# A change to a kernel

A Trainium2 kernel in raw Bass. Each change is traced through the code before it is run; then its result is given, and at the end why.

## The inputs

From the reference program:

~~~python
kernel_name = 'mk_vit_tower_postln_d1_tok_img256_r4_62a9c7'
~~~

The reference program's inputs, by name, type and shape:

~~~text
x: float32 [4, 3, 224, 224]
L0_tok_ln1_g: float32 [192]
L0_tok_ln1_b: float32 [192]
L0_tok_W1: float32 [192, 64]
L0_tok_b1: float32 [64]
L0_tok_ln2_g: float32 [64]
L0_tok_ln2_b: float32 [64]
L0_tok_Wp1: float32 [64, 64]
L0_tok_bp1: float32 [64]
L0_tok_lnp_g: float32 [64]
L0_tok_lnp_b: float32 [64]
L0_tok_Wp2: float32 [64, 64]
L0_tok_bp2: float32 [64]
L0_ffn_gate_w: float32 [64, 8]
L0_ffn_gate_b: float32 [8]
L0_ffn_w1: float32 [8, 64, 256]
L0_ffn_b1: float32 [8, 256]
L0_ffn_w2: float32 [8, 256, 64]
L0_ffn_b2: float32 [8, 64]
~~~

## The kernel

This version passes the check below. Parts that the changes do not touch are left out, as marked.

~~~python
from contextlib import ExitStack
import numpy as np
import concourse.bass as bass
from concourse import mybir
F32 = mybir.dt.float32
F16 = mybir.dt.float16
U32 = mybir.dt.uint32
I32 = mybir.dt.int32
ACT = mybir.ActivationFunctionType
ALU = mybir.AluOpType
AX = mybir.AxisListType
B, CH, IMG, PATCH = 4, 3, 224, 8
HP = IMG // PATCH
ROWS = B * HP
W = HP
D = 64
# ... lines 17 to 19 left out
GW = 4
NB = W // GW
BLK = GW * ROWS
T = ROWS * W
COPIES = 3
E = 8
F = 256
FC = F // 128
CAP = -(-5 * COPIES * T // (4 * E))
KT_FULL = W - GW
KT_REST = T - KT_FULL * 128
KT = KT_FULL + 1
SHARE = 128 - ROWS
NPAIR = KT_FULL // 2 + 1
LAST = NPAIR - 1
ROUND_BLOCKS = [range(0, 5), range(5, NB)]
NR = len(ROUND_BLOCKS)
PARTS = [slice(r.start * GW, r.stop * GW) for r in ROUND_BLOCKS]
RTOK = [len(r) * BLK for r in ROUND_BLOCKS]
RTILES = [(n + E * 127) // 128 for n in RTOK]
RTILE0 = [sum(RTILES[:r]) for r in range(NR)]
NTILE = sum(RTILES)
STRIDE = [-(-n // 128) * 128 for n in RTOK]
RECORD = 66
FILL = 35
FILLS = [-(-(E * STRIDE[r] + 128 * RTILES[r]) // (128 * FILL)) for r in range(NR)]
SROWS = [n * 128 * FILL for n in FILLS]
NOWHERE = 1 << 20
# ... lines 48 to 63 stand in the diff
INF_AS = 10000.0
SPLIT = 256.0
WTOP = 8192.0
KEYS = [slice(0, 64), slice(64, 128)]
G8 = [slice(w, min(w + 2 * GW, W)) for w in range(0, W, 2 * GW)]
# ... lines 69 to 78 left out
                        ("tiles", max(RTILES)), ("strict", ROWS)):
# ... lines 80 to 124 left out
    put("tiles", np.arange(max(RTILES))[None])
# ... lines 126 to 129 left out
def vit_layer(nc, packed, x, w1, w2, b2, out, records, results):
    with ExitStack() as ctx:
        def sb(name, shape, dt=F32):
            return ctx.enter_context(nc.sbuf_tensor(name, shape, dt))
        def sem(name):
            return ctx.enter_context(nc.semaphore(name))
# ... lines 136 to 143 left out
        ones_col = sb("ones_col", [128, 1])
# ... lines 145 to 162 left out
        ew1h = sb("ew1h", [128, E, F], F16)
        ew1l = sb("ew1l", [128, E, F], F16)
        ew2 = sb("ew2", [128, E * FC, D])
        eb1s = sb("eb1s", [128, E * FC])
# ... lines 167 to 181 left out
        KHL = sb("KHL", [128, KT * 128], F16)
# ... lines 183 to 189 left out
        NE = 4
        ex = sb("ex", [128, NE, 2, BLK])
# ... lines 192 to 197 left out
        att = sb("att", [128, BLK])
        xcol = sb("xcol", [D, BLK])
        ident16 = sb("ident16", [128, 128], F16)
        ones_b2 = sb("ones_b2", [PIECES, 128], BF16)
        ones_sq = sb("ones_sq", [ROWS, ROWS])
        record = sb("record", [ROWS, W, RECORD])
# ... lines 204 to 211 stand in the diff
        incl = sb("incl", [ROWS, 2, E, GW])
        cum = sb("cum", [ROWS, NB, E])
# ... lines 214 to 218 left out
        tab_i = sb("tab_i", [1, 2, E], I32)
        tab_t = sb("tab_t", [1, 2, max(RTILES), E])
        tab_k = sb("tab_k", [1, 4, max(RTILES)])
        tab_e = sb("tab_e", [1, NTILE], I32)
        tab_s = sb("tab_s", [1, NTILE], I32)
        lg = sb("lg", [ROWS, 4, GW, E])
        hot = sb("hot", [ROWS, GW, E])
        ones_run = sb("ones_run", [ROWS, E * W])
        ps_small = sb("ps_small", [ROWS, 12, GW])
# ... lines 228 to 234 stand in the diff
        ok_all, od_all, y_all = outcomes[:, 0], outcomes[:, 1], outcomes[:, 2]
        fin_ok, fin_big = part(0, W, D), part(W * D, W, D)
        fin_t, fin_s = V[0:ROWS], h_all
# ... lines 238 to 244 stand in the diff
        o_all = big[0:ROWS].rearrange("p (c w d) -> p c w d", c=COPIES, d=D)
# ... lines 246 to 254 stand in the diff
        pA = pM[0:ROWS, 0:GW * D].rearrange("p (w d) -> p w d", d=D)
        pDen = pM[0:ROWS, GW * D:GW * D + GW]
        pSum = pS[0:ROWS, 3, 2 * D2:2 * D2 + W]
        pDot = pS[0:ROWS, 3, 2 * D2 + W:2 * D2 + 2 * W]
        pTurn = pR[0:TURN, 3, 320:320 + ROWS]
# ... lines 260 to 262 left out
        ld_pack, ld_rest, ld_w1, ld_w2, ld_v = (sem(n) for n in ("ld_pack", "ld_rest", "ld_w1", "ld_w2", "ld_v"))
# ... lines 264 to 279 left out
        s_wscale = sem("s_wscale")
        s_whigh, s_wlow = sem("s_whigh"), sem("s_wlow")
# ... lines 282 to 307 left out
        s_exp = sem("s_exp")
# ... lines 309 to 311 left out
        s_att = sem("s_att")
# ... lines 313 to 324 left out
        s_slot = sem("s_slot")
        s_count = sem("s_count")
        s_tab = sem("s_tab")
        s_ids = sem("s_ids")
        s_id16 = sem("s_id16")
# ... lines 330 to 336 stand in the diff
        sc_y = [sem(f"sc_y{r}") for r in range(NR)]
        ld_y = [sem(f"ld_y{r}") for r in range(NR)]
# ... lines 339 to 371 left out
        def _(sp):
            load_images(sp, (0, 1))
            wait_images(sp, range(CH))
            sp.dma_start(pk[:, EARLY:], packed[:, EARLY:]).then_inc(ld_rest, 16)
            for half in range(2):
                sp.dma_start(ew1[half * D:(half + 1) * D], w1.rearrange("e d f -> d e f")).then_inc(ld_w1, 16)
            sp.dma_start(ew2[:], w2.rearrange("e (c p) d -> p (e c) d", p=128)).then_inc(ld_w2, 16)
            sp.dma_start(b2r[:, 0], b2).then_inc(ld_b2, 16)
            sp.wait_ge(s_f, 1)
            share_values(sp)
            sp.wait_ge(zeroed, 9)
            blank = xtile[:, 0:FILL].rearrange("p n k -> p (n k)")
            for r in range(NR):
                rows_of = records[r].rearrange("(n p k) d -> n p (k d)", p=128, k=FILL)
                for n in range(FILLS[r]):
                    sp.dma_start(rows_of[n], blank).then_inc(s_fill, 16)
# ... lines 388 to 403 stand in the diff
                sp.dma_start(y_all[:, q].rearrange("p w d -> p (w d)"),
                             results[r].rearrange("(p w) d -> p (w d)", p=ROWS)).then_inc(ld_y[r], 16)
            for n in range(NR):
                for c in range(COPIES):
                    sp.wait_ge(s_out, n * COPIES + c + 1)
                    for b in (0, 1):
                        store(sp, n, c, b)
            sp.wait_ge(st_out, 16 * len(PARTS) * COPIES * B)
        @block.gpsimd
        def _(pool):
            nc.gpsimd.memset(half_neg[:], -0.5).then_inc(zeroed, 1)
            nc.gpsimd.memset(ones_col[:], 1.0).then_inc(zeroed, 1)
# ... lines 416 to 419 left out
            nc.gpsimd.memset(cum[:, 0], 0.0).then_inc(zeroed, 1)
            nc.gpsimd.memset(xtile[:, 0:FILL], 0.0).then_inc(zeroed, 1)
            pool.wait_ge(zeroed, 8)
            nc.gpsimd.memset(xtile[:, 0:FILL, D:D + 1].bitcast(I32), NOWHERE).then_inc(zeroed, 1)
# ... lines 424 to 432 left out
            def keys(g):
                for n, (half, src) in enumerate([(slice(0, D), QH), (slice(D, D2), QL)]):
# ... lines 435 to 437 left out
                    if g:
                        tiles = KHL[half, GW * (g - 1) * 128:GW * g * 128].rearrange("p (w r) -> p w r", w=GW)
                        nc.gpsimd.tensor_copy(tiles[:, :, 0:ROWS], f).then_inc(s_khl, 1)
                        continue
                    tiles = KHL[half, 0:KT_FULL * 128].rearrange("p (k w r) -> p k w r", w=GW, r=128)
                    chunks = f[:, :, 0:KT_FULL // GW * SHARE].rearrange("p w (k r) -> p k w r", r=SHARE)
                    nc.gpsimd.tensor_copy(tiles[:, :, :, ROWS:128], chunks).then_inc(s_khl, 1)
# ... lines 445 to 450 left out
            pool.wait_ge(s_khl, 4 + 2 * (NB - 1))
            pool.wait_ge(s_wmax_in, 1)
            nc.gpsimd.partition_all_reduce(wmax[:, 1:2], wmax[:, 0:1], 128,
                                           bass.bass_isa.ReduceOp.max).then_inc(s_wmax, 1)
# ... lines 455 to 483 left out
            def scatter_rows(j):
                r = 0 if j in ROUND_BLOCKS[0] else 1
                pool.wait_ge(s_slot, j + 1)
                pool.wait_ge(s_lo, j + 1)
                pool.wait_ge(s_hi, j + 1)
                pool.wait_ge(s_wt, j + 1)
                if j == 0:
                    pool.wait_ge(s_fill, 16 * sum(FILLS))
                    pool.wait_ge(s_ids, 1)
                for w in range(j * GW, (j + 1) * GW):
                    nc.gpsimd.indirect_dma_start(
                        records[r], bass.IndirectOffsetOnAxis(slot[:, w:w + 1].bitcast(U32), 0), record[:, w], None,
                        bounds_check=SROWS[r] - 1, oob_is_err=False).then_inc(sc_row[r], 16)
            def scatter_results(t):
# ... lines 498 to 517 stand in the diff
                scatter_results(t)
        @block.scalar
        def _(act):
            act.dma_start(pk[:, 0:EARLY], packed[:, 0:EARLY]).then_inc(ld_pack, 16)
            load_images(act, (2, 3))
            def copy_patches(c, g):
# ... lines 524 to 527 left out
                nc.scalar.copy(xt[:, g, 0:n], pS[:, g, 0:n]).then_inc(s_trc, 1)
            def copy_tokens(g):
                act.wait_ge(s_mm, (CH - 1) * NG + g + 1)
                n = (G8[g].stop - G8[g].start) // 2 * ROWS
                nc.scalar.copy(ucols[:, g * BLK:g * BLK + n], pR[:, g, 0:n]).then_inc(s_u, 1)
                if g >= 2:
                    act.wait_ge(s_ssq, g - 1)
                nc.scalar.square(usq[:, g % 2, 0:n], pR[:, g, 0:n]).then_inc(s_u, 1)
# ... lines 536 to 538 left out
            def silu(g):
# ... lines 540 to 543 left out
                nc.scalar.activation(zc[:, g % 2, 0:n], pS[:, g, 0:n], ACT.Identity,
                                     bias=packed_at("bp"), scale=packed_at("gp")).then_inc(s_zc, 1)
                act.wait_ge(s_zc, 2 * g + 1)
                nc.scalar.activation(th[:, g % 2, 0:n], zc[:, g % 2, 0:n], ACT.Tanh, scale=0.5).then_inc(s_zc, 1)
# ... lines 548 to 552 left out
            def copy_f(g):
                act.wait_ge(s_ft, g + 1)
                kind, k = F_BANK[g]
                nc.scalar.copy(QH[:, g * BLK:(g + 1) * BLK], banks[kind][:, k, 0:BLK]).then_inc(s_ftc, 1)
            for c in range(CH):
                wait_images(act, [c])
                for g in (0, 1):
                    order_patches(nc.scalar.copy, c, g).then_inc(s_oa, 1)
# ... lines 561 to 567 left out
            nc.scalar.copy(r2t[:], pTurn).then_inc(s_r2c, 1)
# ... lines 569 to 577 left out
            def weight_high(k):
                if k == 0:
                    act.wait_ge(s_wscale, 1)
                nc.scalar.activation(ew1h[:, 2 * k:2 * k + 2], ew1[:, 2 * k:2 * k + 2], ACT.Identity,
                                     scale=wmax[:, 4:5]).then_inc(s_whigh, 1)
            def take_values(j):
                act.wait_ge(s_av, NPAIR * (j + 1))
                if j:
                    act.wait_ge(s_pnum, j)
                nc.scalar.copy(att[:], pAV).then_inc(s_att, 1)
            def exponentials(j):
                for p in range(NPAIR):
                    g = j * NPAIR + p
                    act.wait_ge(s_S, g + 1)
                    if g >= NE:
# ... lines 593 to 614 stand in the diff
                    nc.scalar.activation(h2_all[:, j * GW + w], pt[:, 2, w], ACT.Copy,
                                         scale=ps_small[:, 5, w:w + 1]).then_inc(s_h2, 1)
                act.wait_ge(s_h2, GW * (j + 1))
                blk = slice(j * GW, (j + 1) * GW)
                nc.scalar.activation(halves[:, blk, 0:D], h2_all[:, blk], ACT.Copy, scale=SPLIT).then_inc(s_hi, 1)
            def dropped_rows(j):
                act.wait_ge(s_drop, 3 * j + 3)
                for w in range(GW):
                    nc.scalar.activation(od_all[:, j * GW + w], h2_all[:, j * GW + w], ACT.Copy,
                                         scale=od_small[:, 2, w:w + 1]).then_inc(s_od, 1)
            def copy_columns(j):
                act.wait_ge(s_h2t, j + 1)
                nc.scalar.copy(xcol[:], pM[0:D, 0:BLK]).then_inc(s_xh, 1)
            def gate_exp(j):
                act.wait_ge(s_lm, j + 1)
                nc.scalar.activation(lg[:, 3], lg[:, 2], ACT.Exp).then_inc(s_pe, 1)
# ... lines 631 to 683 stand in the diff
            for r in range(NR):
                square_final(r)
            for n in range(NR):
# ... lines 687 to 691 left out
        def _(pe):
            MM = pe.matmul
# ... lines 694 to 703 left out
            MM(pR[:, 1, 1:2], packed_at("centre"), b1c[:, 0:1], start=True, stop=True).then_inc(s_b1c, 1)
# ... lines 705 to 715 left out
            def project(c, g):
                pe.wait_ge(s_trc, c * NG + g + 1)
                n = len(pairs_of(g)) * ROWS
                MM(pR[:, g, 0:n], w1c[:, c], xt[:, g, 0:n], start=(c == 0), stop=(c == CH - 1)).then_inc(s_mm, 1)
# ... lines 720 to 763 left out
            MM(pR[0:ROWS, 3, 0:1], b_sq[:], ones_col[0:D], start=True, stop=True).then_inc(s_ew, 1)
# ... lines 765 to 789 left out
            for g in range(NB):
                turn_f(g)
            def tile_values(n):
                return V[:, GW + n] if n < KT_FULL else V[0:KT_REST, W]
# ... lines 794 to 800 stand in the diff
                        pe.wait_ge(s_ftc, 4 + p // 2)
                        pe.wait_ge(s_ql, 4 + p // 2)
# ... lines 803 to 809 stand in the diff
                    for r in halves_:
                        i = MM(o[r], KHL[:, k0 + r.start:k0 + r.stop], QL[:, j * BLK:(j + 1) * BLK],
                               start=False, stop=True)
                i.then_inc(s_S, 1)
            def values(g):
                j, p = divmod(g, NPAIR)
                pe.wait_ge(s_exp, g + 1)
                if p == 0:
                    if j:
                        pe.wait_ge(s_att, j)
                    else:
                        pe.wait_ge(ld_v, 16 * (KT_FULL // GW + GW))
                        pe.wait_ge(s_ftc, NB)
                        pe.wait_ge(s_ql, NB)
# ... lines 824 to 827 left out
                else:
                    i = MM(pR[0:D, 0, 0:BLK], tile_values(2 * p), ex[0:KT_REST, g % NE, 0],
                           start=False, stop=True)
                i.then_inc(s_av, 1)
            def post_sums(j):
# ... lines 833 to 839 stand in the diff
                    q = slice(w * ROWS, (w + 1) * ROWS)
                    MM(pDen[:, w:w + 1], esum[:, j % 2, 0, q], ones_col[:], start=True, stop=True)
                for w in range(GW):
                    q = slice(w * ROWS, (w + 1) * ROWS)
                    i = MM(pA[:, w], att[:, q], packed_at("stack"), start=True, stop=True)
                i.then_inc(s_pnum, 1)
            def post_cols(j):
# ... lines 847 to 854 stand in the diff
            def post_gate(j):
                pe.wait_ge(s_xh, j + 1)
                for w in range(GW):
                    i = MM(pLog[:, w], xcol[:, w * ROWS:(w + 1) * ROWS], packed_at("gate_w", D), start=True, stop=True)
                i.then_inc(s_log, 1)
            def positions(j, blended):
                r = 0 if j in ROUND_BLOCKS[0] else 1
                pe.wait_ge(s_hot, j + 1)
                if blended:
                    pe.wait_ge(s_pt, j + 2)
                first = j == ROUND_BLOCKS[r][0]
                i = MM(pPos, packed_at("strict", ROWS), incl[:, j % 2, :, GW - 1], start=True, stop=first)
                if not first:
# ... lines 868 to 910 stand in the diff
            pe.wait_ge(ld_rest, 16)
            pe.wait_ge(zeroed, 6)
# ... lines 913 to 968 stand in the diff
            class Steps:
# ... lines 970 to 1023 left out
            V_.tensor_copy(ident16[:], ident).then_inc(s_id16, 1)
# ... lines 1025 to 1052 left out
            def take_second(g):
# ... lines 1054 to 1056 left out
                V_.tensor_tensor(ta[:, w], tc[:, w], rows_of(pR, g), ALU.add).then_inc(s_p, 1)
# ... lines 1058 to 1148 left out
            def weight_low(k):
                dve.wait_ge(s_whigh, k + 1)
                V_.scalar_tensor_tensor(ew1l[:, 2 * k:2 * k + 2].rearrange("p e f -> p (e f)"),
                                       ew1[:, 2 * k:2 * k + 2].rearrange("p e f -> p (e f)"), wmax[:, 4:5],
                                       ew1h[:, 2 * k:2 * k + 2].rearrange("p e f -> p (e f)"),
                                       ALU.mult, ALU.subtract).then_inc(s_wlow, 1)
# ... lines 1155 to 1179 left out
            def last_length_root():
                dve.wait_ge(s_proot_in, 2 * NB - 1)
                inverse_root(ps_small[:, 1], ps_small[:, 2], root_s[:])
                dve.sem_inc(s_proot, 1)
            def last_norm_root():
                dve.wait_ge(s_proot_in, 2 * NB)
                dve.wait_ge(s_drop, 3 * (NB - 1))
                inverse_root(ps_small[:, 4], ps_small[:, 5], root_s[:])
                dve.sem_inc(s_proot, 1)
            def last_dropped():
# ... lines 1190 to 1192 left out
                dve.wait_ge(s_od, GW * (NB - 1))
                inverse_root(od_small[:, 1], od_small[:, 2], root_s[:])
                dve.sem_inc(s_drop, 3)
            def post_low(j):
                blk = slice(j * GW, (j + 1) * GW)
                dve.wait_ge(s_hi, j + 1)
                V_.scalar_tensor_tensor(halves[:, blk, D:D2], h2_all[:, blk], SPLIT, halves[:, blk, 0:D],
                                       ALU.mult, ALU.subtract).then_inc(s_lo, 1)
            def post_route(j):
                dve.wait_ge(s_log, j + 1)
                step(V_.tensor_tensor(lg[:, 0], pLog, rows(packed_at("gate_b", ROWS), GW), ALU.add))
                step(V_.tensor_reduce(ps_small[:, 8], lg[:, 0], AX.X, ALU.max))
                V_.tensor_tensor(lg[:, 2], lg[:, 0], bc(ps_small[:, 8], E), ALU.subtract).then_inc(s_lm, 1)
                step(V_.tensor_tensor(lg[:, 1], lg[:, 0], bc(ps_small[:, 8], E), ALU.is_ge))
                step(V_.tensor_tensor(lg[:, 0], lg[:, 1], rows(packed_at("ramp", ROWS), GW), ALU.mult))
                step(V_.tensor_reduce(ps_small[:, 9], lg[:, 0], AX.X, ALU.max))
                blk = slice(j * GW, (j + 1) * GW)
                step(V_.tensor_tensor(ohe[:, :, blk].rearrange("p e w -> p w e"), lg[:, 0], bc(ps_small[:, 9], E),
                                     ALU.is_equal))
                step(V_.tensor_copy(hot[:], ohe[:, :, blk]))
                V_.tensor_tensor_scan(incl[:, j % 2].rearrange("p e w -> p (e w)"), packed_at("reset", ROWS),
                                     hot[:].rearrange("p e w -> p (e w)"), 0.0, ALU.mult, ALU.add).then_inc(s_hot, 1)
            def post_weight(j):
                dve.wait_ge(s_pe, j + 1)
                step(V_.tensor_reduce(ps_small[:, 10], lg[:, 3], AX.X, ALU.add))
                step(V_.reciprocal(ps_small[:, 11], ps_small[:, 10]))
                blk = slice(j * GW, (j + 1) * GW)
                V_.tensor_scalar(record[:, blk, D + 1:D + 2], ps_small[:, 11].unsqueeze(2), wmax[0:ROWS, 6:7], None,
                                ALU.mult).then_inc(s_wt, 1)
            def post_slots(j):
                r = 0 if j in ROUND_BLOCKS[0] else 1
                blk = slice(j * GW, (j + 1) * GW)
                dve.wait_ge(s_hot, j + 1)
                count = incl[:, j % 2, :, GW - 1]
                if j == ROUND_BLOCKS[r][0]:
                    step(V_.tensor_copy(cum[:, j], count))
                else:
                    step(V_.tensor_tensor(cum[:, j], cum[:, j - 1], count, ALU.add))
                dve.wait_ge(s_pos, j + 1)
                step(V_.tensor_tensor(slot_base[:], pPos, packed_at("offset", ROWS)[:, r * E:(r + 1) * E], ALU.add))
                step(V_.tensor_tensor(slot_at[:, 0], incl[:, j % 2], bc(slot_base[:], GW), ALU.add))
# ... lines 1234 to 1244 stand in the diff
                ge, part_ = tab_t[:, 0, 0:n], tab_t[:, 1, 0:n]
                step(V_.tensor_tensor(ge, tab_n[:, 1].unsqueeze(1).broadcast_to([1, n, E]), bc(tiles, E), ALU.is_le))
                step(V_.tensor_reduce(tab_k[:, 0, 0:n], ge, AX.X, ALU.add))
                step(V_.tensor_tensor(part_, ge, tab_n[:, 0].unsqueeze(1).broadcast_to([1, n, E]), ALU.mult))
                step(V_.tensor_reduce(tab_k[:, 1, 0:n], part_, AX.X, ALU.add))
                step(V_.tensor_tensor(tab_k[:, 2, 0:n], tiles, tab_k[:, 1, 0:n], ALU.subtract))
                step(V_.scalar_tensor_tensor(tab_k[:, 3, 0:n], tab_k[:, 0, 0:n], float(k), tab_k[:, 2, 0:n],
                                            ALU.mult, ALU.add))
                step(V_.tensor_scalar(tab_s[:, at:at + n], tab_k[:, 3, 0:n], 128.0, None, ALU.mult))
                V_.tensor_scalar(tab_e[:, at:at + n], tab_k[:, 0, 0:n], float(E - 1), None, ALU.min).then_inc(s_tab, 1)
            def sums(j):
                total = esum[:, j % 2]
                for p in range(NPAIR):
                    g = j * NPAIR + p
                    dve.wait_ge(s_exp, g + 1)
# ... lines 1260 to 1271 left out
                    if j == 0:
# ... lines 1273 to 1275 left out
                            part_max(p - 1)
                        if p == 11:
# ... lines 1278 to 1304 stand in the diff
            def rank_counts():
                step(V_.tensor_reduce(rk_small[:, 0], ohe[:], AX.X, ALU.add))
# ... lines 1307 to 1352 left out
                step(V_.tensor_tensor(ok_all[:, q], fin_big[:, q], bc(fin_small[:, 2, q]), ALU.mult))
            def choose(r, c):
# ... lines 1355 to 1414 stand in the diff
            final_finite(1)
# ... lines 1416 to 1423 left out
def kernel(**inputs):
# ... lines 1425 to 1433 left out
    records = [nc.dram_tensor(f"records{r}", (SROWS[r], RECORD), F32, kind="Internal").ap() for r in range(NR)]
    results = [nc.dram_tensor(f"results{r}", (RTOK[r], D), F32, kind="Internal").ap() for r in range(NR)]
# ... lines 1436 to 1438 left out
~~~

## The check

Each version is built for the chip and then run in the instruction-level simulator with its race detector on. The run must end, and the outputs must be finite and agree with the reference within bounds. A version can fail by a data race, a semaphore race, a deadlock, NaN or inf, wrong values, a read of memory that it has not written, or a refusal by the build. The simulator fills memory that was never written with NaN and refuses most reads of bytes that still belong to an earlier tile. The race detector takes semaphore waits and drains, with what follows from them, as order. Queue order serves between TensorE's matmuls and transposes, except in the row-tile case below; on another engine it does not order a compute instruction's write after an earlier compute instruction's read, whatever the distance. It also counts as data races, when nothing orders them, two engines on one PSUM bank and 32-partition quadrant, reads included; two matmuls from different row tiles of one tiling mode into one bank and quadrant; and two Pool instructions in which different Q7 cores both read or both write the same 16 partitions, the cores being counted from each operand's start partition. A wait on an engine's compute instruction covers its earlier compute instructions. Most reads of SBUF or PSUM bytes last written under another tensor's name are refused, padding included.

## Change 1, to the kernel above

~~~diff
--- before.py
+++ after.py
@@ -48,16 +48,22 @@
 PAIRS = NB * NPAIR
 PIECES = 3
 BF16 = mybir.dt.bfloat16
-LOADS = 5
+LAST_BLOCK = NB - 1
+FIRST_TURN = 9
+NEAR = NPAIR * LAST_BLOCK + 6
 def tile_round(t):
     return max(r for r in range(NR) if t >= RTILE0[r])
-def load_groups():
-    groups = []
+def tile_pairs():
+    pairs = []
     for r in range(NR):
-        for t in range(RTILE0[r], RTILE0[r] + RTILES[r], LOADS):
-            groups.append(range(t, min(t + LOADS, RTILE0[r] + RTILES[r])))
-    return groups
-TILE_GROUPS = load_groups()
+        end = RTILE0[r] + RTILES[r]
+        for t in range(RTILE0[r], end, 2):
+            pairs.append(range(t, min(t + 2, end)))
+    return pairs
+TP = tile_pairs()
+TURNED = NPAIR - FIRST_TURN
+SECOND = next(n for n, tiles in enumerate(TP) if tiles[0] == RTILE0[1])
+IN_TABLE = "the table's own arithmetic keeps every entry inside its tensor"
 EPS = 1e-5
 NORM_EPS = 1e-12
 BIG = 3.4028234663852886e38
@@ -204,8 +210,8 @@
         halves = record[:].rearrange("p w k -> p (w k)").bitcast(F16).rearrange("p (w k) -> p w k", k=2 * RECORD)
         xtile = sb("xtile", [128, NTILE, RECORD])
         x16 = xtile[:].rearrange("p t k -> p (t k)").bitcast(F16).rearrange("p (t k) -> p t k", k=2 * RECORD)
-        xh = sb("xh", [128, 3, 128], F16)
-        hm = sb("hm", [128, 3, FC, 128])
+        xh = sb("xh", [128, 3, 2 * 128], F16)
+        hm = sb("hm", [128, 3, 2, FC, 128])
         b2r = sb("b2r", [1, PIECES, E * D])
         b2_of = sb("b2_of", [1, PIECES, E * D], BF16)
         b2p = sb("b2p", [PIECES, E, D], BF16)
@@ -228,7 +234,6 @@
         h2_all = sb("h2_all", [ROWS, W, D])
         pt = part(14 * GW * D, 4, GW, D)
         fin_small = sb("fin_small", [ROWS, 4, W])
-        ytile = ex[:].rearrange("p n k t -> p (n k t)")[:, 0:NTILE * D].rearrange("p (t d) -> p t d", d=D)
         root_s = sb("root_s", [ROWS, GW])
         od_small = sb("od_small", [ROWS, 3, GW])
         outcomes = img[:].rearrange("p q w r -> p (q w r)").rearrange("p (k w d) -> p k w d", k=3, d=D)
@@ -238,7 +243,7 @@
         weight = sb("weight", [ROWS, GW])
         ohe = sb("ohe", [ROWS, E, W])
         pre = sb("pre", [ROWS, E, W])
-        rk = sb("rk", [ROWS, 3, E, W])
+        rk = ex[0:ROWS].rearrange("p n k t -> p (n k t)")[:, 0:3 * E * W].rearrange("p (n e w) -> p n e w", n=3, e=E)
         rk_small = sb("rk_small", [ROWS, 4, E])
         kept = sb("kept", [ROWS, COPIES, W])
         rkw = sb("rkw", [ROWS, 3, W])
@@ -246,9 +251,15 @@
         pS = ctx.enter_context(nc.psum_tensor("pS", [128, 4, 512], F32))
         pR = ctx.enter_context(nc.psum_tensor("pR", [128, 4, 512], F32))
         pAV = pR[:, 0, 0:BLK]
-        pY = [pR[:, 1, 0:D], pR[:, 2, 0:D], pS[:, 2, 0:D]]
-        pX = [pS[:, 3, 0:64].bitcast(F16), pR[:, 0, 0:64].bitcast(F16)]
         pair_banks = [pS[:, 0:2], pS[:, 2:4], pR[:, 1:3]]
+        def scores_at(g):
+            return pair_banks[g % 3 if g < NEAR else (g - NEAR) % 2]
+        def turned_at(n):
+            return (pR[:, 2] if n < TURNED else pS[:, 2 + n % 2])[:, 0:128].bitcast(F16)
+        def hidden_at(n):
+            return pR[:, 1] if n < TURNED - 1 else pS[:, n % 2]
+        def outputs_at(n):
+            return pR[:, 2, 128:128 + 2 * D] if n < TURNED - 2 else pR[:, 1 + n % 2, 0:2 * D]
         pPos = pR[0:ROWS, 3, 480:480 + E]
         pCnt = pR[0:1, 3, 496:496 + E]
         pM = pR[:, 3, :]
@@ -330,7 +341,7 @@
         s_fill = sem("s_fill")
         s_b2, ld_b2, ld_b2p = sem("s_b2"), sem("ld_b2"), sem("ld_b2p")
         sc_row = [sem(f"sc_row{r}") for r in range(NR)]
-        ld_x = [sem(f"ld_x{g}") for g in range(len(TILE_GROUPS))]
+        ld_x = [sem(f"ld_x{n}") for n in range(len(TP))]
         s_T, s_xt = sem("s_T"), sem("s_xt")
         s_H, s_relu = sem("s_H"), sem("s_relu")
         s_Y, s_yv = sem("s_Y"), sem("s_yv")
@@ -388,16 +399,18 @@
             sp.wait_ge(s_b2, 5)
             for k in range(PIECES):
                 sp.dma_start(b2p[k:k + 1].rearrange("p e d -> p (e d)"), b2_of[:, k]).then_inc(ld_b2p, 16)
-            for g, tiles in enumerate(TILE_GROUPS):
+            for n, tiles in enumerate(TP):
                 r = tile_round(tiles[0])
                 if tiles[0] == RTILE0[r]:
                     sp.wait_ge(s_tab, r + 1)
                     sp.wait_ge(sc_row[r], 16 * GW * len(ROUND_BLOCKS[r]))
                     if r == 0:
                         sp.wait_ge(s_fill, 16 * sum(FILLS))
-                for t in tiles:
-                    start = sp.value_load(tab_s[0:1, t:t + 1], min_val=0, max_val=SROWS[r] - 128)
-                    sp.dma_start(xtile[:, t], records[r][bass.ds(start, 128)]).then_inc(ld_x[g], 16)
+                _, starts = nc.values_load_multi_w_load_instructions(
+                    tab_s[0:1, tiles.start:tiles.stop], engines=(mybir.EngineType.SP,), min_val=0,
+                    max_val=SROWS[r] - 128, skip_runtime_bounds_check_because=IN_TABLE)
+                for t, start in zip(tiles, starts):
+                    sp.dma_start(xtile[:, t], records[r][bass.ds(start, 128)]).then_inc(ld_x[n], 16)
             for r in range(NR):
                 sp.wait_ge(sc_y[r], 16 * RTILES[r])
                 q = PARTS[r]
@@ -498,20 +511,22 @@
                 r = tile_round(t)
                 pool.wait_ge(s_yv, t + 1)
                 nc.gpsimd.indirect_dma_start(
-                    results[r], bass.IndirectOffsetOnAxis(xtile[:, t, D:D + 1].bitcast(U32), 0), ytile[:, t], None,
+                    results[r], bass.IndirectOffsetOnAxis(xtile[:, t, D:D + 1].bitcast(U32), 0), xtile[:, t, 0:D], None,
                     bounds_check=RTOK[r] - 1, oob_is_err=False).then_inc(sc_y[r], 16)
             split_bias()
             last = NB - 1
             for j in range(last):
+                if j == last - 1:
+                    scatter_rows(j - 1)
                 length_root(j)
                 norm_root(j)
-                if j:
+                if 0 < j < last - 1:
                     scatter_rows(j - 1)
                 dropped(j)
-            for t in range(4):
+            for t in range(2):
                 scatter_results(t)
             scatter_rows(last - 1)
-            for t in range(4, 14):
+            for t in range(2, 14):
                 scatter_results(t)
             scatter_rows(last)
             for t in range(14, NTILE):
@@ -593,22 +608,26 @@
                         act.wait_ge(s_av, g + 1 - NE)
                         act.wait_ge(s_es, g + 1 - NE)
                     if p < LAST:
-                        o, i = ex[:, g % NE], pair_banks[g % 3][:, :, 0:BLK]
+                        o, i = ex[:, g % NE], scores_at(g)[:, :, 0:BLK]
                     else:
-                        o, i = ex[0:KT_REST, g % NE, 0], pair_banks[g % 3][0:KT_REST, 0, 0:BLK]
+                        o, i = ex[0:KT_REST, g % NE, 0], scores_at(g)[0:KT_REST, 0, 0:BLK]
                     nc.scalar.activation(o, i, ACT.Exp, scale=1.0 / (SPLIT * SPLIT)).then_inc(s_exp, 1)
                     if j == 1 and p in (3, 5, 7, 8):
                         weight_high((3, 5, 7, 8).index(p))
                     if j and p == 0:
                         take_values(j - 1)
-                    if j > 1 and p == 2:
+                    if j > 1 and p == (0 if j == LAST_BLOCK else 2):
                         gate_exp(j - 2)
                     if j > 1 and p == 5:
                         dropped_rows(j - 2)
                     if j and p == 9:
                         h2_rows(j - 1)
-                    if j and p == LAST:
+                    if j and p == (LAST - 1 if j == LAST_BLOCK else LAST):
                         copy_columns(j - 1)
+                    if j == LAST_BLOCK and p >= FIRST_TURN:
+                        if p >= FIRST_TURN + 2:
+                            relus(p - FIRST_TURN - 2)
+                        take_columns(p - FIRST_TURN)
             def h2_rows(j):
                 act.wait_ge(s_proot, 2 * j + 2)
                 for w in range(GW):
@@ -631,53 +650,66 @@
             def keep_dropped(n, c):
                 act.wait_ge(s_od, PARTS[n].stop)
                 nc.scalar.copy(o_all[:, c, PARTS[n]], od_all[:, PARTS[n]]).then_inc(s_oc, 1)
-            def tile_expert(t):
-                if t == RTILE0[tile_round(t)]:
-                    act.wait_ge(s_tab, tile_round(t) + 1)
-                return act.value_load(tab_e[0:1, t:t + 1], min_val=0, max_val=E - 1)
-            def take_columns(t):
-                act.wait_ge(s_T, t + 1)
-                if t >= 3:
-                    act.wait_ge(s_H, t - 2)
-                nc.scalar.copy(xh[:, t % 3], pX[t % 2]).then_inc(s_xt, 1)
-            def relus(t, e):
-                act.wait_ge(s_H, t + 1)
-                if t >= 3:
-                    act.wait_ge(s_Y, t - 2)
-                for k in range(FC):
-                    nc.scalar.activation(hm[:, t % 3, k], pS[:, t % 2, k * 128:(k + 1) * 128], ACT.Relu,
-                                         bias=eb1s[:].rearrange("p (e k) -> p e k", k=FC)[:, bass.ds(e, 1), k]
-                                         ).then_inc(s_relu, 1)
+            def take_columns(n):
+                act.wait_ge(s_T, n + 1)
+                if n < TURNED and n >= 2:
+                    act.wait_ge(s_Y, n - 1)
+                if n >= 3:
+                    act.wait_ge(s_H, n - 2)
+                k = 128 * len(TP[n])
+                nc.scalar.copy(xh[:, n % 3, 0:k], turned_at(n)[:, 0:k]).then_inc(s_xt, 1)
+            def relus(n):
+                tiles = TP[n]
+                if tiles[0] == RTILE0[tile_round(tiles[0])]:
+                    act.wait_ge(s_tab, tile_round(tiles[0]) + 1)
+                _, of = nc.values_load_multi_w_load_instructions(
+                    tab_e[0:1, tiles.start:tiles.stop], engines=(mybir.EngineType.Activation,), min_val=0, max_val=E - 1,
+                    skip_runtime_bounds_check_because=IN_TABLE)
+                act.wait_ge(s_H, n + 1)
+                if n >= 3:
+                    act.wait_ge(s_Y, n - 2)
+                for q, e in enumerate(of):
+                    for k in range(FC):
+                        o = hidden_at(n)[:, (q * FC + k) * 128:(q * FC + k + 1) * 128]
+                        nc.scalar.activation(hm[:, n % 3, q, k], o, ACT.Relu,
+                                             bias=eb1s[:].rearrange("p (e k) -> p e k", k=FC)[:, bass.ds(e, 1), k]
+                                             ).then_inc(s_relu, 1)
+            def take_pair(n):
+                act.wait_ge(s_Y, n + 1)
+                for q, t in enumerate(TP[n]):
+                    nc.scalar.activation(xtile[:, t, 0:D], outputs_at(n)[:, q * D:(q + 1) * D], ACT.Copy,
+                                         scale=xtile[:, t, D + 1:D + 2]).then_inc(s_yv, 1)
             for j in range(NB):
                 exponentials(j)
             last = NB - 1
             take_values(last)
-            act.wait_ge(s_wscale, 1)
-            take_columns(0)
-            e = tile_expert(0)
-            take_columns(1)
-            for t in range(NTILE):
-                relus(t, e)
-                if t + 2 < NTILE:
-                    take_columns(t + 2)
-                if t + 1 < NTILE:
-                    e = tile_expert(t + 1)
-                if t == 1:
-                    gate_exp(last - 1)
-                if t == 3:
+            gate_exp(last - 1)
+            take_columns(TURNED)
+            relus(TURNED - 2)
+            for n in range(TURNED - 1, len(TP)):
+                relus(n)
+                if n == 8:
+                    copy_columns(last)
+                if n != SECOND:
+                    take_pair(n - 1)
+                if n == SECOND - 1:
+                    take_pair(n)
+                    take_columns(n + 1)
+                if n + 2 < len(TP) and n + 2 != SECOND:
+                    take_columns(n + 2)
+                if n == 3:
                     dropped_rows(last - 1)
-                if t == 7:
+                if n == 7:
                     h2_rows(last)
-                if t == 9:
-                    copy_columns(last)
-                if t == 12:
+                if n == 9:
                     gate_exp(last)
-                if t == 14:
+                if n == 12:
                     dropped_rows(last)
-                if t in (18, 20, 22):
-                    keep_dropped(0, (t - 18) // 2)
-                if t in (24, 26, 28):
-                    keep_dropped(1, (t - 24) // 2)
+                if n in (14, 15, 16):
+                    keep_dropped(0, n - 14)
+                if n in (17, 18, 19):
+                    keep_dropped(1, n - 17)
+            take_pair(len(TP) - 1)
             def square_final(r):
                 act.wait_ge(s_fc, r + 1)
                 nc.scalar.square(fin_ok[:, PARTS[r]], fin_big[:, PARTS[r]]).then_inc(s_fsq, 1)
@@ -794,7 +826,7 @@
             def scores(g):
                 j, p = divmod(g, NPAIR)
                 if g >= 3:
-                    pe.wait_ge(s_exp, g - 2)
+                    pe.wait_ge(s_exp, g - 2 if g < NEAR + 2 else g - 1)
                 if j == 0:
                     pe.wait_ge(s_khl, 4 + 2 * (1 + (2 * p + 1) // GW) if p < LAST else 4)
                     if p in (0, 2):
@@ -803,7 +835,7 @@
                 tiles = 2 if p < LAST else 1
                 for t in range(tiles):
                     k0 = (2 * p + t) * 128
-                    o = pair_banks[g % 3][:, t, 0:BLK]
+                    o = scores_at(g)[:, t, 0:BLK]
                     halves_ = KEYS if p < LAST else KEYS[:1]
                     for r in halves_:
                         MM(o[r], KHL[:, k0 + r.start:k0 + r.stop], QH[:, j * BLK:(j + 1) * BLK], start=True, stop=False)
@@ -833,7 +865,7 @@
                 pe.wait_ge(s_den, j + 1)
                 pe.wait_ge(s_att, j + 1)
                 if j > 1:
-                    pe.wait_ge(s_slot, j - 1)
+                    pe.wait_ge(s_slot, j if j >= LAST_BLOCK - 1 else j - 1)
                 if j:
                     pe.wait_ge(s_lm, j)
                 for w in range(GW):
@@ -847,8 +879,6 @@
                 pe.wait_ge(s_h2, GW * (j + 1))
                 if j:
                     pe.wait_ge(s_slot, j)
-                if j == NB - 2:
-                    pe.wait_ge(s_tab, 1)
                 for w in range(GW):
                     i = pe.transpose(pM[0:D, w * ROWS:(w + 1) * ROWS], h2_all[:, j * GW + w], ident[0:ROWS, 0:ROWS])
                 i.then_inc(s_h2t, 1)
@@ -868,43 +898,58 @@
                     i = MM(pPos, ones_sq[:], cum[:, j - 1], start=False, stop=True)
                 i.then_inc(s_pos, 1)
             def round_counts(r):
-                pe.wait_ge(s_slot, ROUND_BLOCKS[r][-1] + 1)
-                MM(pCnt, ones_col[0:ROWS], cum[:, ROUND_BLOCKS[r][-1]], start=True, stop=True).then_inc(s_count, 1)
-            def tile_expert(t):
-                if t == RTILE0[tile_round(t)]:
-                    pe.wait_ge(s_tab, tile_round(t) + 1)
-                return pe.value_load(tab_e[0:1, t:t + 1], min_val=0, max_val=E - 1)
-            def turn_tile(t):
-                for g, tiles in enumerate(TILE_GROUPS):
-                    if t == tiles[0]:
-                        pe.wait_ge(ld_x[g], 16 * len(tiles))
-                if t >= 2:
-                    pe.wait_ge(s_xt, t - 1)
-                pe.transpose(pX[t % 2], x16[:, t, 0:128], ident16[:]).then_inc(s_T, 1)
-            def hidden(t, e):
-                pe.wait_ge(s_xt, t + 1)
-                if t >= 2:
-                    pe.wait_ge(s_relu, FC * (t - 1))
-                for k in range(FC):
-                    o, q = pS[:, t % 2, k * 128:(k + 1) * 128], slice(k * 128, (k + 1) * 128)
-                    MM(o, ew1h[:, bass.ds(e, 1), q].rearrange("p a f -> p (a f)"), xh[:, t % 3], start=True, stop=False)
-                    i = MM(o, ew1l[:, bass.ds(e, 1), q].rearrange("p a f -> p (a f)"), xh[:, t % 3],
-                           start=False, stop=True)
+                b = ROUND_BLOCKS[r][-1]
+                MM(pCnt, ones_col[0:ROWS], incl[:, b % 2, :, GW - 1], start=True, stop=False)
+                MM(pCnt, ones_col[0:ROWS], cum[:, b - 1], start=False, stop=True).then_inc(s_count, 1)
+            def pair_experts(n):
+                tiles = TP[n]
+                if tiles[0] == RTILE0[tile_round(tiles[0])]:
+                    pe.wait_ge(s_tab, tile_round(tiles[0]) + 1)
+                _, of = nc.values_load_multi_w_load_instructions(
+                    tab_e[0:1, tiles.start:tiles.stop], engines=(mybir.EngineType.PE,), min_val=0, max_val=E - 1,
+                    skip_runtime_bounds_check_because=IN_TABLE)
+                return of
+            def turn_pair(n):
+                pe.wait_ge(ld_x[n], 16 * len(TP[n]))
+                if n < TURNED:
+                    if n:
+                        pe.wait_ge(s_xt, n)
+                    if n >= 3:
+                        pe.wait_ge(s_yv, TP[n - 3].stop)
+                elif n >= TURNED + 2:
+                    pe.wait_ge(s_xt, n - 1)
+                for q, t in enumerate(TP[n]):
+                    i = pe.transpose(turned_at(n)[:, q * 128:(q + 1) * 128], x16[:, t, 0:128], ident16[:])
+                i.then_inc(s_T, 1)
+            def hidden_pair(n, of):
+                pe.wait_ge(s_xt, n + 1)
+                back = n - 1 if n < TURNED - 1 else n - 2
+                if back >= 0:
+                    pe.wait_ge(s_relu, FC * TP[back].stop)
+                for q, e in enumerate(of):
+                    x_of = xh[:, n % 3, q * 128:(q + 1) * 128]
+                    for k in range(FC):
+                        o, f = hidden_at(n)[:, (q * FC + k) * 128:(q * FC + k + 1) * 128], slice(k * 128, (k + 1) * 128)
+                        MM(o, ew1h[:, bass.ds(e, 1), f].rearrange("p a f -> p (a f)"), x_of, start=True, stop=False)
+                        i = MM(o, ew1l[:, bass.ds(e, 1), f].rearrange("p a f -> p (a f)"), x_of,
+                               start=False, stop=True)
                 i.then_inc(s_H, 1)
-            def outputs(t, e):
-                pe.wait_ge(s_relu, FC * (t + 1))
-                if t >= 3:
-                    pe.wait_ge(s_yv, t - 2)
-                y = pY[t % 3]
-                MM(y, ones_b2[:], b2p[:, bass.ds(e, 1)].rearrange("p a d -> p (a d)"), start=True, stop=False)
+            def outputs_pair(n, of):
+                pe.wait_ge(s_relu, FC * TP[n].stop)
+                back = n - 1 if n < TURNED - 2 else n - 2
+                if back >= 0:
+                    pe.wait_ge(s_yv, TP[back].stop)
                 w2_of = ew2[:].rearrange("p (e k) d -> p e k d", k=FC)
-                for k in range(FC):
-                    i = MM(y, hm[:, t % 3, k], w2_of[:, bass.ds(e, 1), k].rearrange("p a d -> p (a d)"),
-                           start=False, stop=(k == FC - 1))
+                for q, e in enumerate(of):
+                    y = outputs_at(n)[:, q * D:(q + 1) * D]
+                    MM(y, ones_b2[:], b2p[:, bass.ds(e, 1)].rearrange("p a d -> p (a d)"), start=True, stop=False)
+                    for k in range(FC):
+                        i = MM(y, hm[:, n % 3, q, k], w2_of[:, bass.ds(e, 1), k].rearrange("p a d -> p (a d)"),
+                               start=False, stop=(k == FC - 1))
                 i.then_inc(s_Y, 1)
             def queue_bases():
                 pe.wait_ge(s_cnt_in, 1)
-                pe.wait_ge(s_tab, NR)
+                pe.wait_ge(s_slot, NB)
                 MM(pM[0:ROWS, 0:E], packed_at("base", ROWS), rk_small[:, 0], start=True, stop=True)
                 MM(pM[0:ROWS, E:2 * E], packed_at("image", ROWS), rk_small[:, 0],
                    start=True, stop=True).then_inc(s_cnt, 1)
@@ -913,56 +958,70 @@
             last = NB - 1
             scores(0)
             scores(1)
+            experts = {}
             for g in range(PAIRS):
-                if g + 2 < PAIRS:
+                j, p = divmod(g, NPAIR)
+                n = p - FIRST_TURN if j == last else -1
+                if n == 0:
+                    pe.wait_ge(ld_w2, 16)
+                    pe.wait_ge(ld_b2p, 16 * PIECES)
+                    pe.wait_ge(s_wscale, 1)
+                    pe.wait_ge(s_whigh, 4)
+                    pe.wait_ge(s_wlow, 4)
+                    pe.wait_ge(s_id16, 1)
+                if n >= 0:
+                    turn_pair(n)
+                if n >= 2:
+                    outputs_pair(n - 2, experts.pop(n - 2))
+                if g + 2 < NEAR + 2:
                     scores(g + 2)
-                j, p = divmod(g, NPAIR)
-                if j and p == 1:
+                elif NEAR < g < PAIRS - 1:
+                    scores(g + 1)
+                if n >= 0:
+                    experts[n] = pair_experts(n)
+                if n >= 1:
+                    hidden_pair(n - 1, experts[n - 1])
+                if j == last and p == 0:
+                    positions(last - 2, False)
+                    round_counts(0)
+                if j and p == (2 if j == last else 1):
                     post_sums(j - 1)
-                if j > 1 and p == 3:
+                if 1 < j < last and p == 3:
                     positions(j - 2, True)
-                if j == last and p == 6:
-                    round_counts(0)
-                if j and p == 9:
+                if j and p == (10 if j == last else 9):
                     post_cols(j - 1)
+                if j == last and p == 11:
+                    post_gate(j - 1)
                 values(g)
-                if j and p == LAST:
+                if 0 < j < last and p == LAST:
                     post_gate(j - 1)
-            pe.wait_ge(ld_w2, 16)
-            pe.wait_ge(ld_b2p, 16 * PIECES)
-            pe.wait_ge(s_wscale, 1)
-            pe.wait_ge(s_whigh, 4)
-            pe.wait_ge(s_wlow, 4)
-            pe.wait_ge(s_id16, 1)
+            positions(last - 1, False)
             pe.wait_ge(s_exp, PAIRS)
-            experts = {}
-            for t in range(2):
-                experts[t] = tile_expert(t)
-                if t == 1:
-                    pe.wait_ge(s_att, NB)
-                turn_tile(t)
-            for i in range(NTILE + 1):
-                if i < NTILE:
-                    hidden(i, experts[i])
-                if i == 1:
+            turn_pair(TURNED)
+            experts[TURNED] = pair_experts(TURNED)
+            for n in range(TURNED - 1, len(TP) + 1):
+                if n < len(TP):
+                    hidden_pair(n, experts[n])
+                if n == 3:
                     post_sums(last)
-                if i == 3:
-                    positions(last - 1, True)
-                if i == 9:
+                if n == 8:
                     post_cols(last)
-                if i == 11:
+                if n == 9:
                     post_gate(last)
-                if i == 14:
+                if n == 10:
                     positions(last, False)
-                if i == 16:
                     round_counts(1)
-                if i == 18:
+                if n == 14:
                     queue_bases()
-                if i:
-                    outputs(i - 1, experts.pop(i - 1))
-                if i + 2 < NTILE:
-                    experts[i + 2] = tile_expert(i + 2)
-                    turn_tile(i + 2)
+                if n != SECOND:
+                    outputs_pair(n - 1, experts.pop(n - 1))
+                if n == SECOND - 1:
+                    outputs_pair(n, experts.pop(n))
+                    turn_pair(n + 1)
+                    experts[n + 1] = pair_experts(n + 1)
+                if n + 2 < len(TP) and n + 2 != SECOND:
+                    turn_pair(n + 2)
+                    experts[n + 2] = pair_experts(n + 2)
         @block.vector
         def _(dve):
             V_ = nc.vector
@@ -1234,11 +1293,12 @@
                 step(V_.tensor_tensor(slot_at[:, 1], slot_at[:, 0], ohe[:, :, blk], ALU.mult))
                 step(V_.tensor_reduce(slot_sum[:], slot_at[:, 1].rearrange("p e w -> p w e"), AX.X, ALU.add))
                 V_.tensor_copy(slot[:, blk], slot_sum[:]).then_inc(s_slot, 1)
+            def table_counts(r):
+                dve.wait_ge(s_count, r + 1)
+                step(V_.tensor_scalar(tab_i[:, 0], pCnt, 127.0, None, ALU.add))
             def tile_table(r):
                 n, at, k = RTILES[r], RTILE0[r], STRIDE[r] // 128
-                dve.wait_ge(s_count, r + 1)
                 tiles = packed_at("tiles", 1)[:, 0:n]
-                step(V_.tensor_scalar(tab_i[:, 0], pCnt, 127.0, None, ALU.add))
                 step(V_.tensor_scalar(tab_i[:, 1], tab_i[:, 0], 7, None, ALU.logical_shift_right))
                 step(V_.tensor_copy(tab_n[:, 0], tab_i[:, 1]))
                 step(V_.tensor_tensor_scan(tab_n[:, 1], ones_run[0:1, 0:E], tab_n[:, 0], 0.0, ALU.mult, ALU.add))
@@ -1278,27 +1338,37 @@
                             expert_scale()
                     if j == 2 and p in (1, 2, 8, 9):
                         weight_low((1, 2, 8, 9).index(p))
-                    if j and p == 3:
+                    if j == LAST_BLOCK and p == 1:
+                        post_weight(j - 2)
+                        table_counts(0)
+                        post_slots(j - 2)
+                    if j == LAST_BLOCK and p == 3:
+                        tile_table(0)
+                    if j and p == (4 if j == LAST_BLOCK else 3):
                         post_blend(j - 1)
                         post_length(j - 1)
-                    if j > 1 and p == 4:
+                    if 1 < j < LAST_BLOCK and p == 4:
                         post_weight(j - 2)
-                    if j and p == 5:
+                    if j and p == (6 if j == LAST_BLOCK else 5):
                         post_center(j - 1)
                         post_variance(j - 1)
-                    if j > 1 and p == 7:
+                    if 1 < j < LAST_BLOCK and p == 7:
                         post_slots(j - 2)
-                    if j == NB - 1 and p == 9:
-                        tile_table(0)
                     if j and p == 10:
                         post_low(j - 1)
+                    if j == LAST_BLOCK and p == 11:
+                        post_route(j - 1)
+                    if j == LAST_BLOCK and p >= FIRST_TURN + 2:
+                        take_pair(p - FIRST_TURN - 2)
                 dve.wait_ge(s_es, j * NPAIR + NPAIR)
                 V_.tensor_tensor(total[:, 0], total[:, 0], total[:, 1], ALU.add).then_inc(s_den, 1)
-                if j:
+                if 0 < j < LAST_BLOCK:
                     post_route(j - 1)
-            def take_tile(t):
-                dve.wait_ge(s_Y, t + 1)
-                V_.tensor_scalar(ytile[:, t], pY[t % 3], xtile[:, t, D + 1:D + 2], None, ALU.mult).then_inc(s_yv, 1)
+            def take_pair(n):
+                dve.wait_ge(s_Y, n + 1)
+                for q, t in enumerate(TP[n]):
+                    V_.tensor_scalar(xtile[:, t, 0:D], outputs_at(n)[:, q * D:(q + 1) * D], xtile[:, t, D + 1:D + 2], None,
+                                    ALU.mult).then_inc(s_yv, 1)
             for j in range(NB):
                 sums(j)
             last = NB - 1
@@ -1355,60 +1425,32 @@
                 q = PARTS[r]
                 dve.wait_ge(s_oc, r * COPIES + c + 1)
                 V_.copy_predicated(o_all[:, c, q], bc(kept[:, c, q].bitcast(U32)), ok_all[:, q]).then_inc(s_out, 1)
+            post_slots(last - 1)
+            post_weight(last - 1)
             post_blend(last)
             post_length(last)
             last_length_root()
-            take_tile(0)
             post_center(last)
             post_variance(last)
-            take_tile(1)
             last_norm_root()
-            take_tile(2)
-            post_weight(last - 1)
-            post_slots(last - 1)
-            for t in range(3, 6):
-                take_tile(t)
+            post_low(last)
+            post_route(last)
+            table_counts(1)
+            post_slots(last)
+            post_weight(last)
+            tile_table(1)
             last_dropped()
-            for t in range(6, 8):
-                take_tile(t)
-            post_low(last)
-            for t in range(8, 11):
-                take_tile(t)
-            post_route(last)
-            for t in range(11, 13):
-                take_tile(t)
-            post_weight(last)
-            take_tile(13)
-            post_slots(last)
-            take_tile(14)
             rank_counts()
-            take_tile(15)
-            tile_table(1)
-            for t in range(16, 19):
-                take_tile(t)
             rank_bases()
-            for t in range(19, 21):
-                take_tile(t)
             rank_own()
-            take_tile(21)
             rank_image()
-            for t in range(22, 24):
-                take_tile(t)
             keep_copies()
-            for t in range(24, 33):
-                take_tile(t)
             final_finite(0)
-            take_tile(33)
             final_bounds(0)
-            take_tile(34)
             final_beyond(0)
-            take_tile(35)
             final_add(0)
-            take_tile(36)
             final_select(0)
-            take_tile(37)
             final_center(0)
-            take_tile(38)
             final_norm(0)
             for c in range(COPIES):
                 choose(0, c)
~~~

### Trace

1. Hunks in order.
- Constants: `LOADS`/`TILE_GROUPS` give way to `TP`, `TURNED`, `SECOND`, `NEAR`, `FIRST_TURN`.
- SBUF: `xh` and `hm` double. `ytile` goes and results go into `xtile[:, t, 0:D]`. `rk` becomes a view of `ex`.
- PSUM: `pX`/`pY` give way to `scores_at`, `turned_at`, `hidden_at`, `outputs_at`.
- `ld_x` is one semaphore per pair, and SP loads starts per pair.
- Pool: order of `scatter_rows`/`scatter_results`.
- ACT: `take_columns`, `relus` and a new `take_pair`; part of the expert work moves into block 6.
- PE: waits in `scores`, `post_sums`, `post_cols`, `round_counts`; pair functions; new main loops.
- DVE: `table_counts`, `take_pair` for the first pairs, new order in `sums` and in the tail.

2. Numbers. ROWS=112, W=28, NB=7, BLK=448, NPAIR=13, PAIRS=91. RTILES=[25,14], NTILE=39. TP has 13 pairs for round 0 (n=12 holds only tile 24) and 7 for round 1, so len=20 and SECOND=13. TURNED=4, NEAR=84. Block 6 covers g=78..90, and n=p-9 is 0..3 at g=87..90.

3. Score banks. `scores(84)` takes pS 0:2, last used by g=81, and waits `s_exp` 82. `scores(85)` takes pS 2:4, last used by 82, and waits 83. `scores(86)` reuses 84's banks and waits 85; `scores(90)` reuses 88's and waits 89. Each g is issued once: up to 85 by `scores(g + 2)`, and 86..90 by `scores(g + 1)` at g=85..89. The last use of pR 1:3 is g=83, and `turn_pair(0)` at g=87 follows `scores(87)`, which waited 86. The reuse is covered.

4. Round 0 table. Can it be built before block 6's tiles need it? PE at p=0 runs `positions(4)` and `round_counts(0)`. DVE at p=1 runs `post_weight(4)` (after ACT's `gate_exp(4)` at p=0), `table_counts(0)` and `post_slots(4)`, then `tile_table(0)` at p=3. PE's next write to pR bank 3 is `post_sums(5)`, which waits `s_slot` 5 and so follows DVE's reads of pCnt and pPos. Pool does `scatter_rows(4)` at j=5, which needs `s_slot` 5 and `s_wt` 5, neither of which depends on Pool's later block 5 roots. SP can then load pair 0. No cycle.

5. Is `s_yv` a semaphore race, now that DVE and ACT both increment it? DVE takes pairs 0 and 1 (values 1..4) and ACT starts at pair 2. `outputs_pair(2)` itself waits only `s_yv` 2. But at PE n=3 `post_sums(last)` stands before it and waits `s_den` 7, which DVE raises after `take_pair(1)`. A wait on an engine's compute instruction covers its earlier compute instructions, so ACT's first increment follows DVE's fourth.

6. Bank pR 2 in block 6. For n<4 `turned_at(n)` is pR bank 2, columns 0:128; for n<2 `outputs_at(n)` is `pR[:, 2, 128:128 + 2 * D]`. Both share the bank over all 128 partitions. PE at g=89 issues `turn_pair(2)` after `s_xt` 2, then `outputs_pair(0)` after `s_relu` 4. ACT's `take_columns(2)` waits `s_T` 3 and `s_Y` 1, so PE's writes are finished. `turn_pair(3)` waits `s_xt` 3 and `s_yv` 2, so both readers are done before PE writes again. PE is kept apart from each reader.

7. What keeps the two readers apart? DVE at p=11 runs `take_pair(0)`: `dve.wait_ge(s_Y, 1)`, then `tensor_scalar` reads pR bank 2, columns 128:256. ACT at p=11 runs `take_columns(2)`: `s_T` 3, `s_Y` 1, then `nc.scalar.copy` reads pR bank 2, columns 0:128.
- ACT after DVE? ACT's waits up to there are `s_S` 90 and `s_av`/`s_es` 86 for exp 89, `s_h2t`, `s_tab`, `s_H` 1, `s_T` 3, `s_Y` 1. PE's part behind these waits `s_xt` 2, `s_relu` 4 and `ld_x[2]`. None comes after DVE's read; `s_yv` is not waited.
- DVE after ACT? DVE waits `s_exp` 90, which is the exp before `relus(0)` on ACT, and `s_log` 6 in `post_route(5)`. `post_gate(5)` follows `hidden_pair(1)`, which waits `s_xt` 2 and `s_relu` 4. `take_columns(2)` is `s_xt` 3, which is later.
Neither direction has an edge.

8. The next trip. PE at g=90: `turn_pair(3)`, then `outputs_pair(1)` into the same bank 2, raising `s_Y` to 2. ACT's `take_columns(3)` waits `s_T` 4 and `s_Y` 2; DVE's `take_pair(1)` waits `s_exp` 91 and `s_Y` 2. ACT's exp 90 precedes `take_columns(3)`, so `s_exp` 91 does not cover it. Both reads are released by the same increment, so they can really overlap. The Trainium skill's PSUM page says ScalarE reading with VectorE reading one bank and quadrant raises the collision even at disjoint columns, and the check counts reads too.

9. After the block, `outputs_at(2)` is pR 1 and later outputs alternate pR 1 and 2. Turns are in pS 2 and 3, hidden tiles in pS 0 and 1 from n=3. There ACT alone reads outputs, turns and hidden tiles, so the reader conflict does not recur. PE's `outputs_pair(n)` waits for the pair two back.

10. Could a deadlock come earlier? ACT at p=11 needs `post_cols(5)` from PE p=10 for `copy_columns(5)`, then hidden 0 from PE p=10, then outputs 0 from PE p=11. `outputs_pair(0)` needs `relus(0)`, which stands before `take_columns(2)`. `post_gate(5)` needs `s_xh` 6, already given. `turn_pair(3)` needs DVE's `take_pair(0)`, whose `post_route(5)` follows `post_gate(5)`. `post_sums(6)` needs `s_slot` 6, and `positions(5)` was issued before it. Round 1 loads need `scatter_rows(6)`, behind results 2..13, which is `s_yv` 14 and reached by pair 6; `turn_pair(13)` is issued only after outputs 11 and 12. No cycle found.

11. SBUF: `hm` grows 3072 bytes and `xh` 768 per partition, `rk` frees 2688. The net is 1152 bytes; the total cannot be formed from the printed lines. In-place results in `xtile` follow the transpose of the same tile through `s_T`, `s_H` and `s_Y`.

12. Weighing. Banks, tables and semaphore order are mostly closed by printed waits. The reads of pR bank 2 by ACT (`take_columns(2)`, `take_columns(3)`) and DVE (`take_pair(0)`, `take_pair(1)`) have no order either way on any schedule, and the fault is independent of the data. The forecast is a PSUM bank conflict reported as a data race.

Verdict before the run: it fails with a data race (chance of passing: 10 in 100).

### Result

The version failed with a data race.

~~~text
PsumBankConflict: PSUM bank conflict (core 0): DVE READ(pR) and the earlier Activation READ(pR) both use PSUM bank 6, partitions 0-31, and nothing orders them: the earlier instruction is Activation instruction #226 and engine DVE is only synchronized with Activation instructions through #225.
Prior Instruction I-1455 : ACT TensorCopy wait:S[s_Y]>=1 out=[dt.float16@xh_set+512:[[768, 128], [1, 256]]] in=[dt.float16@pR_set+2048:[[4096, 128], [1, 256]]]  update:S[s_xt]++1
Current Instruction I-6785 : DVE TensorScalarPtr wait:S[s_Y]>=1 out=[dt.float32@xtile_set:[[2574, 128], [1, 64]]] in=[dt.float32@pR_set+1152:[[2048, 128], [1, 64]], dt.float32@xtile_set+65:[[2574, 128], [1, 1]]] op0=AluOpType.mult reverse0=False op1=AluOpType.bypass reverse1=False apply_transpose=False is_tensor_scalar_addr=False is_scalar_tensor_tensor=False is_tensor_tensor_scan=False negate_second_output=False  update:S[s_yv]++1
~~~

## Trying a fix

Step 7 found it: bank 6 is pR 2, the Activation copy raising `s_xt` at `s_Y`>=1 is `take_columns(2)`, and the DVE read at +1152 is `take_pair(0)`. A repair by waits must order both reader pairs, step 8's included; waiting on `s_yv` does.

~~~diff
--- before.py
+++ after.py
@@ -654,5 +654,5 @@
                 act.wait_ge(s_T, n + 1)
                 if n < TURNED and n >= 2:
-                    act.wait_ge(s_Y, n - 1)
+                    act.wait_ge(s_yv, TP[n - 2].stop)
                 if n >= 3:
                     act.wait_ge(s_H, n - 2)
~~~

`take_columns(2)` and `take_columns(3)` now follow `take_pair(0)` and `take_pair(1)`, and `turn_pair(3)`, behind `s_xt` 3, keeps `take_pair(1)` after `take_columns(2)`. `s_yv` implies the replaced `s_Y`. The new deadlock risk looks closed: `post_route(5)` needs only `copy_columns(5)` and `relus(0)`, and the second DVE read needs `relus(1)`, all earlier on ACT. A second fault hidden behind the first, in left-out lines or the reordered tail, is the larger doubt. Chance of passing: 80 in 100.

The patched version passed the check.

The pass confirms that no unordered access and no deadlock remain in the simulator; the patched version was not run on a chip. The patch cures the fault. It gives up an overlap: `take_columns(2)` and `take_columns(3)` on Activation now each wait for both DVE reads of a pair, and so for `post_route(5)`, which stands before them on DVE. The forecast's "needs only `copy_columns(5)` and `relus(0)`" is incomplete: `hidden_pair(1)`, ahead of `post_gate(5)`, also waits `s_xt` 2, from `take_columns(1)`. That copy stands before `relus(0)` on Activation, so no cycle follows from it.

## Why change 1 failed

The rule comes from the Trainium skill's page on PSUM and from the check: two engines may not touch one bank and quadrant unordered, reads and disjoint columns included. The first kernel kept `pX` and `pY` in different banks.

A chip would be harmed when the reads overlap: that page measures `PSUM_COLLISION` and wrong data for ScalarE and VectorE reads.

The trace in hindsight. The forecast before the run was right. Steps 7 and 8 decided it, and they hold; the `s_relu` 4 bound of step 7 fits the reported #225. The recount agrees: 39 tiles, 20 pairs, NEAR 84, `s_exp` 90 at g=89, and 3072 + 768 - 2688 = 1152 bytes. The failing run stopped before it could report the second pair of step 8, `take_pair(1)` against `take_columns(3)`; the patched version orders it by `s_yv` 4. Its pass settles, for the simulator, the doubts over deadlock in step 10 and SBUF space in step 11. For the `s_yv` race of step 5 it shows only that the patched version, with its added `s_yv` waits on Activation, has none. The space total in step 11 rested on left-out lines.

To carry over. When a change moves two PSUM regions into one bank and quadrant and different engines read them, look for waits that order the two readers against each other, directly or through other engines; an increment by the writer that releases both does not.
